# A change to a kernel

A Trainium2 kernel in raw Bass. Each change is traced through the code before it is run; then its result is given, and at the end why.

## The inputs

The reference program's inputs, by name, type and shape:

~~~text
dense_ctx: float32 [512, 16]
ids: int32 [512, 39]
tbl_0: float32 [125000, 16]
tbl_1: float32 [125000, 16]
tbl_2: float32 [125000, 16]
tbl_3: float32 [12500, 16]
tbl_4: float32 [12500, 16]
tbl_5: float32 [12500, 16]
tbl_6: float32 [125000, 16]
tbl_7: float32 [12500, 16]
tbl_8: float32 [125000, 16]
tbl_9: float32 [12500, 16]
tbl_10: float32 [1250, 16]
tbl_11: float32 [12500, 16]
tbl_12: float32 [125000, 16]
tbl_13: float32 [1000, 16]
tbl_14: float32 [12500, 16]
tbl_15: float32 [125000, 16]
tbl_16: float32 [12500, 16]
tbl_17: float32 [125000, 16]
tbl_18: float32 [125000, 16]
tbl_19: float32 [125000, 16]
tbl_20: float32 [125000, 16]
tbl_21: float32 [125000, 16]
tbl_22: float32 [125000, 16]
tbl_23: float32 [125000, 16]
tbl_24: float32 [1250, 16]
tbl_25: float32 [1000, 16]
tbl_26: float32 [1250, 16]
tbl_27: float32 [1000, 16]
tbl_28: float32 [1000, 16]
tbl_29: float32 [12500, 16]
tbl_30: float32 [12500, 16]
tbl_31: float32 [1000, 16]
tbl_32: float32 [1000, 16]
tbl_33: float32 [1000, 16]
tbl_34: float32 [1250, 16]
tbl_35: float32 [1000, 16]
tbl_36: float32 [1000, 16]
tbl_37: float32 [1000, 16]
tbl_38: float32 [12500, 16]
W_top1: float32 [400, 512]
b_top1: float32 [512]
W_top2: float32 [512, 256]
b_top2: float32 [256]
W_top3: float32 [256, 1]
L0_rec_W0: float32 [128, 1521]
L0_rec_b0: float32 [128]
L0_rec_W1: float32 [128, 4992]
L0_rec_b1: float32 [128]
L0_rec_W2: float32 [128, 4992]
L0_rec_b2: float32 [128]
~~~

## The kernel

This version passes the check below.

~~~python
from contextlib import ExitStack
import concourse.bass as bass
from concourse import mybir
B, F, D, H = 512, 39, 16, 128
P = 128
COLS = 512
TILES_PER_GROUP = COLS // P
GROUPS = B * D // COLS
TILES = GROUPS * TILES_PER_GROUP
GB = COLS // D
TB = P // D
GROUP_ROWS = GB * F
GATHERS = -(-GROUP_ROWS // P)
ROW_PARTS = -(-GROUP_ROWS // GATHERS)
SLOT_ROWS = ROW_PARTS * GATHERS
J1 = F + 1
COPIES = P // F
PAIRS = COPIES * F
BLOCKS = -(-(F // 2 + 1) // COPIES)
REP_ROWS = PAIRS + BLOCKS - 1
UNITS = COLS // H
CHUNKS = -(-F // UNITS)
WIDTH = [min(UNITS, F - UNITS * c) for c in range(CHUNKS)]
T_BANKS = 5
ACT_CHUNKS = [0, 1, 3, 5, 7, 9]
DVE_CHUNKS = [c for c in range(CHUNKS) if c not in ACT_CHUNKS]
NA, ND = len(ACT_CHUNKS), len(DVE_CHUNKS)
SLOTS = F - ND * UNITS + 1
SLOT = {c: UNITS * i for i, c in enumerate(ACT_CHUNKS)}
PARTNER = dict(zip(DVE_CHUNKS, ACT_CHUNKS))
B1_SLOT = SLOTS - 1
HALF = SLOTS // 2
LEFT = (HALF, 6, 3, 2)
BEHIND = 2
SECOND_SLOTS = 3
SLOT_USES = (BLOCKS - 1) // SECOND_SLOTS
RED = 4
X0_LOADS = COPIES + 1
W2_LOADS = [(0, SLOTS), (SLOTS, F)]
SPLIT_J = 30
W2_PIECES = [(0, 6), (6, 12), (12, SLOTS), (SLOTS, SPLIT_J)]
SPLIT_G_SLOTS = 3
SMALL_LOADS = 7 + TILES_PER_GROUP
WARM_UP = (5, 3, 0, 2)
WT1_LOADS = 3
PIECES = [(0, 3), (3, 4)]
TOP1, TOP2 = 512, 256
M1, M2 = TOP1 // P, TOP2 // P
FORM_AT = [6 + 4 * b for b in range(BLOCKS)]
PAIR_AT = [p + 5 for p in FORM_AT]
X0T_AT = 8
AHEAD = 2
GATHERS_EARLY = 3
GATHERS_AT = (3, 1, 3, 0)
G_AT = 2
G_COPY_AT = 5
BIAS_AT = 5
X1_LO_AT = 36
X1_LO_LAST_AT = 2
Z0_AT = 4
SUM_AT = (1, 3, 5, 7)
def tower_program(nc, ids, starts, table, dense_t, pair_a, pair_b, w1, w2, b0, b1, b2,
                  top1, top_b1, top2, top_b2, top3, identity, sample_mask, out):
    f32, f32r, i32 = mybir.dt.float32, mybir.dt.float32r, mybir.dt.int32
    ALU = mybir.AluOpType
    ACT = mybir.ActivationFunctionType
    AX = mybir.AxisListType
    ctx = ExitStack()
    with ctx:
        def sb(name, shape, dt=f32):
            return ctx.enter_context(nc.sbuf_tensor(name, shape, dt))
        def pb(name, shape):
            return ctx.enter_context(nc.psum_tensor(name, shape, f32))
        def sem(name):
            return ctx.enter_context(nc.semaphore(name))
        ids_all = sb("ids_all", [ROW_PARTS, GROUPS * GATHERS], i32)
        table_at = sb("table_at", [ROW_PARTS, GATHERS], i32)
        idx = sb("idx", [ROW_PARTS, GATHERS], i32)
        emb = sb("emb", [ROW_PARTS, GATHERS * D])
        emb_dram = nc.dram_tensor("emb_scratch", (GROUPS * ROW_PARTS, GATHERS * D), f32, kind="Internal").ap()
        rep = sb("rep", [REP_ROWS, COLS])
        shared = sb("shared", [P, 4, COLS])
        first = shared[0:PAIRS, SECOND_SLOTS, :]
        second = shared[0:PAIRS, 0:SECOND_SLOTS, :]
        x0t = sb("x0t", [P, TILES_PER_GROUP, J1])
        diag = sb("diag", [P, TILES_PER_GROUP, J1, TB])
        pairs = sb("pairs", [PAIRS, 2, COLS])
        x1 = sb("x1", [P, COLS])
        x1_hi = sb("x1_hi", [P, COLS], f32r)
        x1_lo = sb("x1_lo", [P, COLS], f32r)
        prod = sb("prod", [P, TILES_PER_GROUP, SLOTS, H])
        x2 = sb("x2", [P, 2, H])
        G = sb("G", [P, J1, B])
        w1_hi = sb("w1_hi", [P, F * H], f32r)
        w1_lo = sb("w1_lo", [P, F * H], f32r)
        w_pair = sb("w_pair", [PAIRS, BLOCKS * H])
        ident = sb("ident", [F, F])
        mask = sb("mask", [P, TB])
        z0 = sb("z0", [P, B])
        bias = sb("bias", [P, 2 + M1 + M2])
        bias16 = sb("bias16", [P, 1])
        wt1 = shared
        dense = sb("dense", [D, B])
        w3 = sb("w3", [P, M2])
        flat_g = G[:, :, :].rearrange("p j b -> p (j b)")
        w1_raw = flat_g[:, 0:F * H]
        at = F * H
        pair_a_raw = flat_g[0:PAIRS, at:at + BLOCKS * H]
        at += BLOCKS * H
        pair_b_raw = flat_g[0:PAIRS, at:at + BLOCKS * H]
        at = SPLIT_J * H
        w2_hi, w2_lo = w1_hi[:, 0:at], w1_lo[:, 0:at]
        g_hi = [w1_hi[:, at:at + B], w1_hi[:, at + B:at + 2 * B], x1_hi[:, :]]
        g_lo = [w1_lo[:, at:at + B], w1_lo[:, at + B:at + 2 * B], x1_lo[:, :]]
        flat_p = prod[:, :, :, :].rearrange("p a j h -> p (a j h)")
        w2_raw = flat_p[:, 0:F * H]
        at = F * H
        wt2 = flat_p[:, at:at + M1 * TOP2].rearrange("p (c n) -> p c n", c=M1)
        at += M1 * TOP2
        h1 = flat_p[:, at:at + M1 * B].rearrange("p (c n) -> p c n", c=M1)
        at += M1 * B
        h2 = flat_p[:, at:at + M2 * B].rearrange("p (c n) -> p c n", c=M2)
        at += M2 * B
        z2 = flat_p[:, at:at + B]
        y = flat_p[0:1, at + B:at + 2 * B]
        t_bank = [pb(f"t_bank{i}", [P, COLS]) for i in range(T_BANKS)]
        x0t_bank = pb("x0t_bank", [P, COLS])
        x1_bank = pb("x1_bank", [P, COLS])
        small_bank = pb("small_bank", [P, COLS])
        h1_bank = [x1_bank, x0t_bank, t_bank[2], t_bank[3]]
        h2_bank = [t_bank[1], t_bank[4]]
        g_psum = small_bank[:, 0:TB * J1].rearrange("p (j b) -> p j b", b=TB)
        x0t_psum = x0t_bank[:, 0:TILES_PER_GROUP * F].rearrange("p (s f) -> p s f", f=F)
        ids_loaded = sem("ids_loaded")
        w_loaded = sem("w_loaded")
        small_loaded = sem("small_loaded")
        ones_set = sem("ones_set")
        bias16_ready = sem("bias16_ready")
        index_ready = sem("index_ready")
        gathered = sem("gathered")
        emb_stored = sem("emb_stored")
        w_split_hi = sem("w_split_hi")
        w_split_lo = sem("w_split_lo")
        w_pair_ready = sem("w_pair_ready")
        x0_loaded = sem("x0_loaded")
        first_ready = sem("first_ready")
        second_ready = [sem(f"second_ready{i}") for i in range(SECOND_SLOTS)]
        x0t_mm = sem("x0t_mm")
        x0t_ready = sem("x0t_ready")
        pair_ready = sem("pair_ready")
        pair_mm = sem("pair_mm")
        x1_ready = sem("x1_ready")
        x1_hi_ready = sem("x1_hi_ready")
        x1_lo_ready = sem("x1_lo_ready")
        z0_ready = sem("z0_ready")
        t_mm = sem("t_mm")
        act_scaled = sem("act_scaled")
        dve_scaled = sem("dve_scaled")
        summed = sem("summed")
        folded = [sem(f"folded{i}") for i in range(TILES_PER_GROUP)]
        last_folded = sem("last_folded")
        diag_ready = sem("diag_ready")
        g_mm = sem("g_mm")
        g_copied = sem("g_copied")
        w2_loaded = [sem(f"w2_loaded{i}") for i in range(len(W2_LOADS))]
        w2_hi_ready = sem("w2_hi_ready")
        w2_lo_ready = sem("w2_lo_ready")
        g_hi_ready = sem("g_hi_ready")
        g_lo_ready = sem("g_lo_ready")
        z2_mm = sem("z2_mm")
        z2_ready = sem("z2_ready")
        wt1_loaded = sem("wt1_loaded")
        wt2_loaded = sem("wt2_loaded")
        top_mm = sem("top_mm")
        h_ready = sem("h_ready")
        y_ready = sem("y_ready")
        y_stored = sem("y_stored")
        block = ctx.enter_context(nc.Block())
        def scaled_before(t, c):
            tile, chunk = (t, c - T_BANKS) if c >= T_BANKS else (t - 1, c - T_BANKS + CHUNKS)
            if chunk in ACT_CHUNKS:
                return act_scaled, tile * NA + (ACT_CHUNKS.index(chunk) + 1)
            return dve_scaled, tile * ND + (DVE_CHUNKS.index(chunk) + 1)
        @block.sync
        def _(sp):
            sp.dma_start(ids_all[:, :], ids).then_inc(ids_loaded, 16)
            sp.dma_start(table_at[:, :], starts).then_inc(ids_loaded, 16)
            sp.dma_start(pair_a_raw, pair_a).then_inc(w_loaded, 16)
            sp.dma_start(pair_b_raw, pair_b).then_inc(w_loaded, 16)
            sp.dma_start(w1_raw, w1).then_inc(w_loaded, 16)
            for slot in range(TILES_PER_GROUP):
                sp.dma_start(prod[:, slot, B1_SLOT, :], b1.to_broadcast([P, H])).then_inc(small_loaded, 16)
            sp.dma_start(mask[:, :], sample_mask).then_inc(small_loaded, 16)
            sp.dma_start(ident[:, :], identity).then_inc(small_loaded, 16)
            sp.dma_start(bias[:, 0:1], b0).then_inc(small_loaded, 16)
            sp.dma_start(bias[:, 1:2], b2).then_inc(small_loaded, 16)
            sp.dma_start(bias[:, 2:2 + M1], top_b1).then_inc(small_loaded, 16)
            sp.dma_start(bias[:, 2 + M1:], top_b2).then_inc(small_loaded, 16)
            sp.dma_start(w3[:, :], top3).then_inc(small_loaded, 16)
            emb_rows = emb_dram.rearrange("p (i d) -> (p i) d", d=D)
            def store_rows(g):
                sp.wait_ge(gathered, (g + 1) * (16 * GATHERS))
                sp.dma_start(emb_dram[bass.ds(g * ROW_PARTS, ROW_PARTS), :], emb[:, :]).then_inc(emb_stored, 16)
            def load_x0(g, at_once):
                sp.wait_ge(emb_stored, (g + 1) * 16)
                src = emb_rows[bass.ds(g * SLOT_ROWS, GROUP_ROWS), :].rearrange("(b f) d -> f b d", f=F)
                for row in range(0, REP_ROWS, F):
                    n = min(F, REP_ROWS - row)
                    if row == 0 or at_once:
                        sp.dma_start(rep[row:row + n, :].rearrange("f (b d) -> f b d", d=D), src[0:n]).then_inc(x0_loaded, 16)
                    else:
                        if row == F:
                            sp.wait_ge(x0_loaded, g * (16 * X0_LOADS) + 16)
                        sp.dma_start(rep[row:row + n, :], rep[0:n, :]).then_inc(x0_loaded, 16)
            def factors(g):
                sp.wait_ge(x0_loaded, (g + 1) * (16 * X0_LOADS))
                for i in range(COPIES):
                    row = -i * BLOCKS % F
                    sp.dma_start(shared[i * F:(i + 1) * F, SECOND_SLOTS, :], rep[row:row + F, :]).then_inc(first_ready, 16)
                for b in range(1, BLOCKS):
                    if b > SECOND_SLOTS:
                        sp.wait_ge(pair_ready, g * BLOCKS + (b + 1 - SECOND_SLOTS))
                    k = (b - 1) % SECOND_SLOTS
                    sp.dma_start(second[:, k, :], rep[b:b + PAIRS, :]).then_inc(second_ready[k], 16)
            store_rows(0)
            load_x0(0, at_once=True)
            factors(0)
            def next_group(g, at_once):
                sp.wait_ge(pair_ready, g * BLOCKS)
                sp.wait_ge(x0t_mm, g)
                store_rows(g)
                load_x0(g, at_once)
                factors(g)
            next_group(1, at_once=True)
            with sp.Fori(2, GROUPS) as g:
                next_group(g, at_once=False)
            sp.wait_ge(pair_ready, GROUPS * BLOCKS)
            sp.dma_start(wt1[:, 0:3, :], top1[0:3 * P, :].rearrange("(c p) n -> p c n", p=P)).then_inc(wt1_loaded, 16)
            sp.dma_start(wt1[0:D, 3, :], top1[3 * P:, :]).then_inc(wt1_loaded, 16)
            sp.dma_start(dense[:, :], dense_t).then_inc(wt1_loaded, 16)
            for i, (a, b) in enumerate(W2_LOADS):
                sp.wait_ge(summed, (TILES - TILES_PER_GROUP + i + 1) * RED)
                sp.dma_start(w2_raw[:, a * H:b * H], w2[:, a * H:b * H]).then_inc(w2_loaded[i], 16)
            sp.wait_ge(summed, TILES * RED)
            sp.dma_start(wt2, top2.rearrange("(c p) n -> p c n", p=P)).then_inc(wt2_loaded, 16)
            sp.wait_ge(y_ready, 1)
            sp.dma_start(out.rearrange("b o -> o b"), y).then_inc(y_stored, 16)
            sp.wait_ge(y_stored, 16)
        @block.gpsimd
        def _(pool):
            pool.memset(x0t[:, :, :], 1.0).then_inc(ones_set, 1)
            pool.wait_ge(ids_loaded, 16 * 2)
            def index(g, first=False):
                if not first:
                    pool.wait_ge(gathered, g * (16 * GATHERS))
                pool.tensor_tensor(idx[:, :], ids_all[:, bass.ds(g * GATHERS, GATHERS)], table_at[:, :],
                                   ALU.add).then_inc(index_ready, 1)
                pool.wait_ge(index_ready, g + 1)
                if not first:
                    pool.wait_ge(emb_stored, g * 16)
            def gather(i):
                pool.indirect_dma_start(
                    out=emb[:, i * D:(i + 1) * D], out_offset=None, in_=table,
                    in_offset=bass.IndirectOffsetOnAxis(ap=idx[:, i:i + 1], axis=0),
                ).then_inc(gathered, 16)
            def diagonal(t, slot, first):
                pool.wait_ge(x0t_ready, t + 1)
                if not first:
                    pool.wait_ge(g_mm, t - TILES_PER_GROUP + 1)
                pool.tensor_tensor(
                    diag[:, slot, :, :],
                    x0t[:, slot, :].unsqueeze(2).to_broadcast([P, J1, TB]),
                    mask[:, :].unsqueeze(1).to_broadcast([P, J1, TB]), ALU.mult).then_inc(diag_ready, 1)
            def scaled(t):
                pool.wait_ge(act_scaled, (t + 1) * NA)
                pool.wait_ge(dve_scaled, (t + 1) * ND)
            def fold(slot):
                pool.dma_start(prod[:, slot, 0:HALF, :].rearrange("p j h -> p (j h)"),
                               prod[:, slot, HALF:, :].rearrange("p j h -> p (j h)"),
                               accum_op=ALU.add).then_inc(folded[slot], 16)
            for g in range(AHEAD):
                index(g, first=g == 0)
                for i in range(GATHERS):
                    gather(i)
            pool.wait_ge(small_loaded, 16 * SMALL_LOADS)
            index(AHEAD)
            for i in range(GATHERS_EARLY):
                gather(i)
            def group(g, first=False, gathers=True, early=True):
                for s in range(TILES_PER_GROUP):
                    t = g * TILES_PER_GROUP + s
                    if early and s == TILES_PER_GROUP - 1:
                        index(g + AHEAD + 1)
                    fold_before = not (first and s == 0)
                    if fold_before:
                        scaled(t - 1)
                    diagonal(t, s, first)
                    if fold_before:
                        fold((s - 1) % TILES_PER_GROUP)
                    if gathers:
                        begin = GATHERS_EARLY + sum(GATHERS_AT[:s])
                        for i in range(begin, begin + GATHERS_AT[s]):
                            gather(i)
                    if early and s == TILES_PER_GROUP - 1:
                        for i in range(GATHERS_EARLY):
                            gather(i)
            group(0, first=True)
            with pool.Fori(1, GROUPS - AHEAD - 1) as g:
                group(g)
            group(GROUPS - AHEAD - 1, early=False)
            group(GROUPS - AHEAD, gathers=False, early=False)
            group(GROUPS - 1, gathers=False, early=False)
        @block.tensor
        def _(pe):
            def pair_product(g, b):
                pe.wait_ge(pair_ready, g * BLOCKS + (b + 1))
                if b == 0 and not (isinstance(g, int) and g == 0):
                    pe.wait_ge(x1_ready, g)
                pe.matmul(x1_bank[:, :], w_pair[:, b * H:(b + 1) * H], pairs[:, b % 2, :],
                          start=b == 0, stop=b == BLOCKS - 1).then_inc(pair_mm, 1)
            def transpose_x0(g, first):
                if first:
                    pe.wait_ge(x0_loaded, 16 * X0_LOADS)
                for s in range(TILES_PER_GROUP):
                    mm = pe.transpose(x0t_psum[:, s, :], rep[0:F, s * P:(s + 1) * P], ident[:, :])
                mm.then_inc(x0t_mm, 1)
            def g_product(t, slot):
                pe.wait_ge(summed, (t + 1) * RED)
                pe.wait_ge(diag_ready, t + 1)
                if not (isinstance(t, int) and t == 0):
                    pe.wait_ge(g_copied, t)
                pe.matmul(small_bank[:, 0:TB * J1], x2[:, slot % 2, :],
                          diag[:, slot, :, :].rearrange("p j b -> p (j b)"),
                          start=True, stop=True).then_inc(g_mm, 1)
            def t_chunk(t, s, c, first_tile, then_x0t):
                if then_x0t is not None:
                    pe.wait_ge(x0_loaded, (then_x0t + 1) * (16 * X0_LOADS))
                    pe.wait_ge(x0t_ready, then_x0t * TILES_PER_GROUP)
                if not (first_tile and c < T_BANKS):
                    pe.wait_ge(*scaled_before(t, c))
                cols = slice(c * COLS, c * COLS + WIDTH[c] * H)
                acc = t_bank[c % T_BANKS][:, 0:WIDTH[c] * H]
                hi, lo = x1_hi[:, s * P:(s + 1) * P], x1_lo[:, s * P:(s + 1) * P]
                pe.matmul(acc, hi, w1_hi[:, cols], start=True, stop=False)
                pe.matmul(acc, hi, w1_lo[:, cols], start=False, stop=False)
                pe.matmul(acc, lo, w1_hi[:, cols], start=False, stop=True).then_inc(t_mm, 1)
            def group(g, first=False, last=False):
                for s in range(TILES_PER_GROUP):
                    t = g * TILES_PER_GROUP + s
                    pe.wait_ge(x1_lo_ready, g * len(PIECES) + (1 if s < 3 else 2))
                    for c in range(CHUNKS):
                        p = s * CHUNKS + c
                        t_chunk(t, s, c, first and s == 0, g + 1 if p == X0T_AT and not last else None)
                        if c == G_AT and not (first and s <= BEHIND):
                            g_product(t - BEHIND - 1, (s - BEHIND - 1) % TILES_PER_GROUP)
                        if not last:
                            if p == X0T_AT:
                                transpose_x0(g + 1, False)
                            if p in PAIR_AT:
                                pair_product(g + 1, PAIR_AT.index(p))
            def warm_up(n):
                for _ in range(n):
                    pe.matmul(t_bank[T_BANKS - 1][:, :], w_pair[:, 0:P], w_pair[:, 0:COLS], start=True, stop=True)
            pe.wait_ge(w_pair_ready, 1)
            warm_up(WARM_UP[0])
            pe.wait_ge(small_loaded, 16 * SMALL_LOADS)
            transpose_x0(0, True)
            warm_up(WARM_UP[1])
            for b in range(BLOCKS):
                pair_product(0, b)
                warm_up(WARM_UP[2])
            warm_up(WARM_UP[3])
            pe.wait_ge(w_split_lo, 1)
            group(0, first=True)
            with pe.Fori(1, GROUPS - 1) as g:
                group(g)
            group(GROUPS - 1, last=True)
            g_product(TILES - 3, 1)
            def first_layer(m, rows, weights, features, start=False, stop=False):
                return pe.matmul(h1_bank[m][:, :], wt1[0:rows, weights, m * P:(m + 1) * P], features,
                                 start=start, stop=stop)
            pe.wait_ge(wt1_loaded, 16 * WT1_LOADS)
            pe.wait_ge(z0_ready, GROUPS)
            for m in range(M1):
                if m == 2:
                    pe.wait_ge(act_scaled, TILES * NA)
                    pe.wait_ge(dve_scaled, TILES * ND)
                if m == M1 - 1:
                    g_product(TILES - 2, 2)
                first_layer(m, P, 0, z0[:, :], start=True)
                first_layer(m, D, 3, dense[:, :])
            g_product(TILES - 1, 3)
            z2_bank = t_bank[0][:, :]
            pe.wait_ge(g_copied, TILES)
            for loaded in w2_loaded:
                pe.wait_ge(loaded, 16)
            for j in range(SPLIT_J, F):
                pe.matmul(z2_bank, w2_raw[:, j * H:(j + 1) * H], G[:, j, :], start=j == SPLIT_J, stop=False)
            for m in range(M1):
                first_layer(m, P, 1, G[:, F, :])
            for j in range(SPLIT_J):
                for i, (begin, end) in enumerate(W2_PIECES):
                    if j == begin:
                        pe.wait_ge(w2_lo_ready, i + 1)
                pe.wait_ge(g_hi_ready, j + 1)
                hi, lo, slot = w2_hi[:, j * H:(j + 1) * H], w2_lo[:, j * H:(j + 1) * H], j % SPLIT_G_SLOTS
                pe.matmul(z2_bank, hi, g_hi[slot], start=False, stop=False)
                pe.matmul(z2_bank, lo, g_hi[slot], start=False, stop=False)
                pe.wait_ge(g_lo_ready, j + 1)
                pe.matmul(z2_bank, hi, g_lo[slot], start=False, stop=j == SPLIT_J - 1).then_inc(z2_mm, 1)
            pe.wait_ge(z2_ready, 1)
            for m in range(M1):
                first_layer(m, P, 2, z2, stop=True).then_inc(top_mm, 1)
            pe.wait_ge(wt2_loaded, 16)
            for m in range(M2):
                for c in range(M1):
                    pe.wait_ge(h_ready, c + 1)
                    mm = pe.matmul(h2_bank[m][:, :], wt2[:, c, m * P:(m + 1) * P], h1[:, c, :],
                                   start=c == 0, stop=c == M1 - 1)
                mm.then_inc(top_mm, 1)
            for m in range(M2):
                pe.wait_ge(h_ready, M1 + m + 1)
                mm = pe.matmul(small_bank[0:1, :], w3[:, m:m + 1], h2[:, m, :], start=m == 0, stop=m == M2 - 1)
            mm.then_inc(top_mm, 1)
        @block.scalar
        def _(act):
            def copy_x0t(g, s, first):
                t = g * TILES_PER_GROUP + s
                act.wait_ge(x0t_mm, g + 1)
                if not first:
                    prev = t - TILES_PER_GROUP
                    act.wait_ge(act_scaled, (prev + 1) * NA)
                    act.wait_ge(dve_scaled, (prev + 1) * ND)
                    act.wait_ge(diag_ready, prev + 1)
                act.activation(x0t[:, s, 0:F], x0t_psum[:, s, :], ACT.Copy).then_inc(x0t_ready, 1)
            def bias_x1(g, first):
                act.wait_ge(pair_mm, (g + 1) * BLOCKS)
                if not first:
                    act.wait_ge(x1_lo_ready, g * len(PIECES))
                    act.wait_ge(z0_ready, g)
                act.activation(x1[:, :], x1_bank[:, :], ACT.Identity, bias=bias[:, 0:1]).then_inc(x1_ready, 1)
            def split_x1_hi(g, i, first):
                a, b = PIECES[i]
                act.wait_ge(x1_ready, g + 1)
                if not first:
                    act.wait_ge(t_mm, (g - 1) * (TILES_PER_GROUP * CHUNKS) + b * CHUNKS)
                act.activation(x1_hi[:, a * P:b * P], x1[:, a * P:b * P], ACT.Copy).then_inc(x1_hi_ready, 1)
            def copy_g(t, g, s):
                act.wait_ge(g_mm, t + 1)
                act.activation(G[:, :, bass.ds(g * GB + s * TB, TB)], g_psum, ACT.Copy).then_inc(g_copied, 1)
            def scale_chunk(t, s, c, first):
                act.wait_ge(t_mm, t * CHUNKS + (c + 1))
                if c == ACT_CHUNKS[0]:
                    act.wait_ge(x0t_ready, t + 1)
                    if not first:
                        act.wait_ge(summed, (t - TILES_PER_GROUP + 1) * RED)
                for u in range(WIDTH[c]):
                    j = c * UNITS + u
                    last = act.activation(prod[:, s, SLOT[c] + u, :], t_bank[c % T_BANKS][:, u * H:(u + 1) * H],
                                          ACT.Copy, scale=x0t[:, s, j:j + 1])
                last.then_inc(act_scaled, 1)
            def group(g, first=False, last=False):
                for s in range(TILES_PER_GROUP):
                    t = g * TILES_PER_GROUP + s
                    for c in ACT_CHUNKS:
                        scale_chunk(t, s, c, first)
                        if s == 0 and c == ACT_CHUNKS[1]:
                            split_x1_hi(g, 1, first)
                        if c == 0:
                            if s > 0 and not last:
                                copy_x0t(g + 1, s - 1, False)
                            if s == 0 and not first:
                                copy_x0t(g, TILES_PER_GROUP - 1, False)
                        if c == G_COPY_AT and not (first and s <= BEHIND):
                            copy_g(t - BEHIND - 1, g if s > BEHIND else g - 1, (s - BEHIND - 1) % TILES_PER_GROUP)
                        if not last:
                            if s == 3 and c == BIAS_AT:
                                bias_x1(g + 1, False)
                                split_x1_hi(g + 1, 0, False)
            act.wait_ge(w_loaded, 16 * 3)
            act.activation(w1_hi[:, :], w1_raw, ACT.Copy).then_inc(w_split_hi, 1)
            act.wait_ge(ones_set, 1)
            act.wait_ge(small_loaded, 16 * SMALL_LOADS)
            for s in range(TILES_PER_GROUP):
                copy_x0t(0, s, True)
            bias_x1(0, True)
            split_x1_hi(0, 0, True)
            group(0, first=True)
            with act.Fori(1, GROUPS - 1) as g:
                group(g)
            group(GROUPS - 1, last=True)
            copy_g(TILES - 3, GROUPS - 1, 1)
            def split_w2_hi(i):
                begin, end = W2_PIECES[i]
                for k, (a, b) in enumerate(W2_LOADS):
                    if a <= begin < b:
                        act.wait_ge(w2_loaded[k], 16)
                cols = slice(begin * H, end * H)
                act.activation(w2_hi[:, cols], w2_raw[:, cols], ACT.Copy).then_inc(w2_hi_ready, 1)
            act.wait_ge(t_mm, TILES * CHUNKS)
            for i in range(3):
                split_w2_hi(i)
            copy_g(TILES - 2, GROUPS - 1, 2)
            split_w2_hi(3)
            copy_g(TILES - 1, GROUPS - 1, 3)
            act.wait_ge(g_copied, TILES)
            for j in range(SPLIT_J):
                if j >= SPLIT_G_SLOTS:
                    act.wait_ge(z2_mm, j - SPLIT_G_SLOTS + 1)
                act.activation(g_hi[j % SPLIT_G_SLOTS], G[:, j, :], ACT.Copy).then_inc(g_hi_ready, 1)
            act.wait_ge(bias16_ready, 1)
            act.wait_ge(z2_mm, SPLIT_J)
            act.activation(z2, t_bank[0][:, :], ACT.Identity, bias=bias16[:, 0:1]).then_inc(z2_ready, 1)
            for m in range(M1):
                act.wait_ge(top_mm, m + 1)
                act.activation(h1[:, m, :], h1_bank[m][:, :], ACT.Relu, bias=bias[:, 2 + m:3 + m]).then_inc(h_ready, 1)
            for m in range(M2):
                act.wait_ge(top_mm, M1 + m + 1)
                act.activation(h2[:, m, :], h2_bank[m][:, :], ACT.Relu,
                               bias=bias[:, 2 + M1 + m:3 + M1 + m]).then_inc(h_ready, 1)
            act.wait_ge(top_mm, M1 + M2 + 1)
            act.activation(y, small_bank[0:1, :], ACT.Copy).then_inc(y_ready, 1)
        @block.vector
        def _(dve):
            def form_pairs(g, b, at_start):
                if b == 0:
                    dve.wait_ge(first_ready, (g + 1) * (16 * COPIES))
                else:
                    k = (b - 1) % SECOND_SLOTS
                    dve.wait_ge(second_ready[k], g * (16 * SLOT_USES) + 16 * ((b - 1) // SECOND_SLOTS + 1))
                if not (at_start and b < 2):
                    dve.wait_ge(pair_mm, g * BLOCKS + max(b - 1, 0))
                dve.tensor_tensor(pairs[:, b % 2, :], first, rep[0:PAIRS, :] if b == 0 else second[:, k, :],
                                  ALU.mult).then_inc(pair_ready, 1)
            def split_x1_lo(g, i):
                a, b = PIECES[i]
                dve.wait_ge(x1_hi_ready, g * len(PIECES) + (i + 1))
                dve.tensor_tensor(x1_lo[:, a * P:b * P], x1[:, a * P:b * P], x1_hi[:, a * P:b * P],
                                  ALU.subtract).then_inc(x1_lo_ready, 1)
            def scale_chunk(t, s, c):
                partner = PARTNER[c]
                dve.wait_ge(t_mm, t * CHUNKS + (c + 1))
                dve.wait_ge(act_scaled, t * NA + (ACT_CHUNKS.index(partner) + 1))
                for u in range(UNITS):
                    j = c * UNITS + u
                    unit = prod[:, s, SLOT[partner] + u, :]
                    last = dve.scalar_tensor_tensor(unit, t_bank[c % T_BANKS][:, u * H:(u + 1) * H],
                                                    x0t[:, s, j:j + 1], unit, ALU.mult, ALU.add)
                last.then_inc(dve_scaled, 1)
            def sum_z0(g):
                dve.wait_ge(x1_ready, g + 1)
                dve.tensor_reduce(z0[:, bass.ds(g * GB, GB)], x1[:, :].rearrange("p (b d) -> p b d", d=D),
                                  AX.X, ALU.add).then_inc(z0_ready, 1)
            def fold_last(t, slot):
                dve.wait_ge(act_scaled, (t + 1) * NA)
                dve.wait_ge(dve_scaled, (t + 1) * ND)
                dve.tensor_tensor(prod[:, slot, 0:HALF, :], prod[:, slot, 0:HALF, :], prod[:, slot, HALF:, :],
                                  ALU.add).then_inc(last_folded, 1)
            def sum_over_j(t, g, slot, i, by_dve=False):
                if i > 0:
                    dve.wait_ge(summed, t * RED + i)
                elif by_dve:
                    dve.wait_ge(last_folded, 1)
                else:
                    dve.wait_ge(folded[slot], (g + 1) * 16)
                n = LEFT[i] // 2
                left, right = prod[:, slot, 0:n, :], prod[:, slot, LEFT[i] - n:LEFT[i], :]
                out = left
                if i == RED - 1:
                    if not (isinstance(t, int) and t < 2):
                        dve.wait_ge(g_mm, t - 1)
                    out = x2[:, slot % 2, :].unsqueeze(1)
                dve.tensor_tensor(out, left, right, ALU.add).then_inc(summed, 1)
            def group(g, first=False, last=False):
                for s in range(TILES_PER_GROUP):
                    t = g * TILES_PER_GROUP + s
                    for c in range(CHUNKS):
                        p = s * CHUNKS + c
                        if c in DVE_CHUNKS:
                            scale_chunk(t, s, c)
                        if not last:
                            if p in FORM_AT:
                                form_pairs(g + 1, FORM_AT.index(p), False)
                            if p == X1_LO_AT:
                                split_x1_lo(g + 1, 0)
                        if p == X1_LO_LAST_AT:
                            split_x1_lo(g, 1)
                        if p == Z0_AT:
                            sum_z0(g)
                        if c in SUM_AT and not (first and s < BEHIND):
                            sum_over_j(t - BEHIND, g if s >= BEHIND else g - 1, (s - BEHIND) % TILES_PER_GROUP,
                                       SUM_AT.index(c))
            dve.wait_ge(w_loaded, 16 * 3)
            dve.tensor_tensor(w_pair[:, :], pair_a_raw, pair_b_raw, ALU.add).then_inc(w_pair_ready, 1)
            dve.wait_ge(w_split_hi, 1)
            dve.tensor_tensor(w1_lo[:, :], w1_raw, w1_hi[:, :], ALU.subtract).then_inc(w_split_lo, 1)
            dve.wait_ge(small_loaded, 16 * SMALL_LOADS)
            dve.tensor_scalar(bias16[:, :], bias[:, 1:2], float(D), None, ALU.mult).then_inc(bias16_ready, 1)
            for b in range(BLOCKS):
                form_pairs(0, b, True)
            split_x1_lo(0, 0)
            group(0, first=True)
            with dve.Fori(1, GROUPS - 1) as g:
                group(g)
            group(GROUPS - 1, last=True)
            for i in range(RED):
                sum_over_j(TILES - 2, GROUPS - 1, 2, i)
            fold_last(TILES - 1, 3)
            for i in range(RED):
                sum_over_j(TILES - 1, GROUPS - 1, 3, i, by_dve=True)
            def split_w2_lo(i):
                begin, end = W2_PIECES[i]
                cols = slice(begin * H, end * H)
                dve.wait_ge(w2_hi_ready, i + 1)
                dve.tensor_tensor(w2_lo[:, cols], w2_raw[:, cols], w2_hi[:, cols],
                                  ALU.subtract).then_inc(w2_lo_ready, 1)
            for i in range(3):
                split_w2_lo(i)
            for j in range(SPLIT_J):
                if j == 3:
                    split_w2_lo(3)
                slot = j % SPLIT_G_SLOTS
                dve.wait_ge(g_hi_ready, j + 1)
                dve.tensor_tensor(g_lo[slot], G[:, j, :], g_hi[slot], ALU.subtract).then_inc(g_lo_ready, 1)
def kernel(**inputs):
    import numpy as np
    import concourse.bacc as _bacc
    from concourse.bass_utils import run_bass_kernel_spmd as _run
    w0 = np.asarray(inputs["L0_rec_W0"]).reshape(H, F, F)
    def in_blocks(w, keep):
        wide = np.concatenate([w, w], axis=0)
        wide = np.ascontiguousarray(np.concatenate([wide, wide], axis=1))
        out = np.zeros((BLOCKS, COPIES, F, H), w.dtype)
        for b in range(BLOCKS):
            for i in range(COPIES):
                if keep(b + i * BLOCKS):
                    out[b, i] = wide[-i * BLOCKS % F:, b:].diagonal()[:, 0:F].T
        return out.reshape(BLOCKS, PAIRS, H).transpose(1, 0, 2).reshape(PAIRS, BLOCKS * H)
    def by_k(w):
        return np.ascontiguousarray(np.asarray(w).reshape(H, F, H).transpose(2, 1, 0)).reshape(H, F * H)
    sample_mask = np.repeat(np.eye(TB, dtype=np.float32), D, axis=0)
    tables = [np.asarray(inputs[f"tbl_{f}"]) for f in range(F)]
    start = np.cumsum([0] + [t.shape[0] for t in tables[:-1]])
    starts = np.zeros(SLOT_ROWS, np.int32)
    starts[:GROUP_ROWS] = np.tile(start, GB)
    ids = np.asarray(inputs["ids"]).reshape(GROUPS, GROUP_ROWS)
    padding = np.zeros((GROUPS, SLOT_ROWS - GROUP_ROWS), ids.dtype)
    ids = np.concatenate([ids, padding], axis=1).reshape(GROUPS, ROW_PARTS, GATHERS).transpose(1, 0, 2)
    arrays = {
        "ids": np.ascontiguousarray(ids).reshape(ROW_PARTS, GROUPS * GATHERS),
        "starts": starts.reshape(ROW_PARTS, GATHERS),
        "table": np.concatenate(tables),
        "dense_t": np.ascontiguousarray(np.asarray(inputs["dense_ctx"]).T),
        "pair_a": in_blocks(w0.transpose(1, 2, 0), lambda shift: 2 * shift < F),
        "pair_b": in_blocks(w0.transpose(2, 1, 0), lambda shift: 0 < 2 * shift < F),
        "w1": by_k(inputs["L0_rec_W1"]),
        "w2": by_k(inputs["L0_rec_W2"]),
        "b0": np.asarray(inputs["L0_rec_b0"]).reshape(H, 1),
        "b1": np.asarray(inputs["L0_rec_b1"]).reshape(1, H),
        "b2": np.asarray(inputs["L0_rec_b2"]).reshape(H, 1),
        "top1": np.ascontiguousarray(inputs["W_top1"]),
        "top_b1": np.ascontiguousarray(np.asarray(inputs["b_top1"]).reshape(M1, P).T),
        "top2": np.ascontiguousarray(inputs["W_top2"]),
        "top_b2": np.ascontiguousarray(np.asarray(inputs["b_top2"]).reshape(M2, P).T),
        "top3": np.ascontiguousarray(np.asarray(inputs["W_top3"]).reshape(M2, P).T),
        "identity": np.eye(F, dtype=np.float32),
        "sample_mask": sample_mask,
    }
    nc = _bacc.Bacc("TRN2", target_bir_lowering=False, num_devices=1)
    aps = {n: nc.dram_tensor(f"in_{n}", a.shape, mybir.dt.from_np(a.dtype), kind="ExternalInput").ap()
           for n, a in arrays.items()}
    out = nc.dram_tensor("out_y", (B, 1), mybir.dt.float32, kind="ExternalOutput").ap()
    tower_program(nc, out=out, **aps)
    r = _run(nc, [{f"in_{n}": a for n, a in arrays.items()}], core_ids=[0])
    return r.results[0]["out_y"]
~~~

## The check

Each version is built for the chip and then run in the instruction-level simulator with its race detector on. The run must end, and the outputs must be finite and agree with the reference within bounds. A version can fail by a data race, a semaphore race, a deadlock, NaN or inf, wrong values, a read of memory that it has not written, or a refusal by the build. The simulator fills memory that was never written with NaN and refuses most reads of bytes that still belong to an earlier tile. The race detector takes semaphore waits and drains, with what follows from them, as order. Queue order serves between TensorE's matmuls and transposes, except in the row-tile case below; on another engine it does not order a compute instruction's write after an earlier compute instruction's read, whatever the distance. It also counts as data races, when nothing orders them, two engines on one PSUM bank and 32-partition quadrant, reads included; two matmuls from different row tiles of one tiling mode into one bank and quadrant; and two Pool instructions in which different Q7 cores both read or both write the same 16 partitions, the cores being counted from each operand's start partition. A wait on an engine's compute instruction covers its earlier compute instructions. Most reads of SBUF or PSUM bytes last written under another tensor's name are refused, padding included.

## Change 1, to the kernel above

~~~diff
--- before.py
+++ after.py
@@ -50,8 +50,8 @@
 PAIR_AT = [p + 5 for p in FORM_AT]
 X0T_AT = 8
 AHEAD = 2
-GATHERS_EARLY = 3
-GATHERS_AT = (3, 1, 3, 0)
+GATHERS_EARLY = 9
+INDEX_TILE = 1
 G_AT = 2
 G_COPY_AT = 5
 BIAS_AT = 5
@@ -75,10 +75,10 @@
             return ctx.enter_context(nc.semaphore(name))
         ids_all = sb("ids_all", [ROW_PARTS, GROUPS * GATHERS], i32)
         table_at = sb("table_at", [ROW_PARTS, GATHERS], i32)
-        idx = sb("idx", [ROW_PARTS, GATHERS], i32)
-        emb = sb("emb", [ROW_PARTS, GATHERS * D])
+        idx = sb("idx", [ROW_PARTS, 2, GATHERS], i32)
+        emb = sb("emb", [ROW_PARTS, 2, GATHERS * D])
         emb_dram = nc.dram_tensor("emb_scratch", (GROUPS * ROW_PARTS, GATHERS * D), f32, kind="Internal").ap()
-        rep = sb("rep", [REP_ROWS, COLS])
+        rep = sb("rep", [REP_ROWS, 2, COLS])
         shared = sb("shared", [P, 4, COLS])
         first = shared[0:PAIRS, SECOND_SLOTS, :]
         second = shared[0:PAIRS, 0:SECOND_SLOTS, :]
@@ -198,42 +198,45 @@
             sp.dma_start(bias[:, 2 + M1:], top_b2).then_inc(small_loaded, 16)
             sp.dma_start(w3[:, :], top3).then_inc(small_loaded, 16)
             emb_rows = emb_dram.rearrange("p (i d) -> (p i) d", d=D)
-            def store_rows(g):
+            def store_rows(g, half):
                 sp.wait_ge(gathered, (g + 1) * (16 * GATHERS))
-                sp.dma_start(emb_dram[bass.ds(g * ROW_PARTS, ROW_PARTS), :], emb[:, :]).then_inc(emb_stored, 16)
-            def load_x0(g, at_once):
+                sp.dma_start(emb_dram[bass.ds(g * ROW_PARTS, ROW_PARTS), :], emb[:, half, :]).then_inc(emb_stored, 16)
+            def load_x0(g, half, at_once):
                 sp.wait_ge(emb_stored, (g + 1) * 16)
                 src = emb_rows[bass.ds(g * SLOT_ROWS, GROUP_ROWS), :].rearrange("(b f) d -> f b d", f=F)
                 for row in range(0, REP_ROWS, F):
                     n = min(F, REP_ROWS - row)
                     if row == 0 or at_once:
-                        sp.dma_start(rep[row:row + n, :].rearrange("f (b d) -> f b d", d=D), src[0:n]).then_inc(x0_loaded, 16)
+                        sp.dma_start(rep[row:row + n, half, :].rearrange("f (b d) -> f b d", d=D), src[0:n]).then_inc(x0_loaded, 16)
                     else:
                         if row == F:
-                            sp.wait_ge(x0_loaded, g * (16 * X0_LOADS) + 16)
-                        sp.dma_start(rep[row:row + n, :], rep[0:n, :]).then_inc(x0_loaded, 16)
-            def factors(g):
-                sp.wait_ge(x0_loaded, (g + 1) * (16 * X0_LOADS))
+                            sp.wait_ge(x0_loaded, (g + 1) * (16 * X0_LOADS) - 16 * (X0_LOADS - 1))
+                        sp.dma_start(rep[row:row + n, half, :], rep[0:n, half, :]).then_inc(x0_loaded, 16)
+            def factors(g, half):
+                if not (isinstance(g, int) and g == 0):
+                    sp.wait_ge(pair_ready, g * BLOCKS)
+                sp.wait_ge(x0_loaded, g * (16 * X0_LOADS) + 16 * X0_LOADS)
                 for i in range(COPIES):
                     row = -i * BLOCKS % F
-                    sp.dma_start(shared[i * F:(i + 1) * F, SECOND_SLOTS, :], rep[row:row + F, :]).then_inc(first_ready, 16)
+                    sp.dma_start(shared[i * F:(i + 1) * F, SECOND_SLOTS, :], rep[row:row + F, half, :]).then_inc(first_ready, 16)
                 for b in range(1, BLOCKS):
                     if b > SECOND_SLOTS:
                         sp.wait_ge(pair_ready, g * BLOCKS + (b + 1 - SECOND_SLOTS))
                     k = (b - 1) % SECOND_SLOTS
-                    sp.dma_start(second[:, k, :], rep[b:b + PAIRS, :]).then_inc(second_ready[k], 16)
-            store_rows(0)
-            load_x0(0, at_once=True)
-            factors(0)
-            def next_group(g, at_once):
-                sp.wait_ge(pair_ready, g * BLOCKS)
-                sp.wait_ge(x0t_mm, g)
-                store_rows(g)
-                load_x0(g, at_once)
-                factors(g)
-            next_group(1, at_once=True)
-            with sp.Fori(2, GROUPS) as g:
-                next_group(g, at_once=False)
+                    sp.dma_start(second[:, k, :], rep[b:b + PAIRS, half, :]).then_inc(second_ready[k], 16)
+            def x0_of(g, half, at_once):
+                if not (isinstance(g, int) and g < 2):
+                    sp.wait_ge(x0t_mm, g - 1)
+                store_rows(g, half)
+                load_x0(g, half, at_once)
+            x0_of(0, 0, at_once=True)
+            factors(0, 0)
+            x0_of(1, 1, at_once=True)
+            with sp.Fori(1, GROUPS - 2, 2) as odd:
+                for g, half in ((odd, 1), (odd + 1, 0)):
+                    factors(g, half)
+                    x0_of(g + 1, 1 - half, at_once=False)
+            factors(GROUPS - 1, 1)
             sp.wait_ge(pair_ready, GROUPS * BLOCKS)
             sp.dma_start(wt1[:, 0:3, :], top1[0:3 * P, :].rearrange("(c p) n -> p c n", p=P)).then_inc(wt1_loaded, 16)
             sp.dma_start(wt1[0:D, 3, :], top1[3 * P:, :]).then_inc(wt1_loaded, 16)
@@ -250,18 +253,18 @@
         def _(pool):
             pool.memset(x0t[:, :, :], 1.0).then_inc(ones_set, 1)
             pool.wait_ge(ids_loaded, 16 * 2)
-            def index(g, first=False):
-                if not first:
-                    pool.wait_ge(gathered, g * (16 * GATHERS))
-                pool.tensor_tensor(idx[:, :], ids_all[:, bass.ds(g * GATHERS, GATHERS)], table_at[:, :],
+            def index(g, half):
+                if not (isinstance(g, int) and g < 2):
+                    pool.wait_ge(gathered, (g - 1) * (16 * GATHERS))
+                pool.tensor_tensor(idx[:, half, :], ids_all[:, bass.ds(g * GATHERS, GATHERS)], table_at[:, :],
                                    ALU.add).then_inc(index_ready, 1)
                 pool.wait_ge(index_ready, g + 1)
-                if not first:
-                    pool.wait_ge(emb_stored, g * 16)
-            def gather(i):
+                if not (isinstance(g, int) and g < 2):
+                    pool.wait_ge(emb_stored, (g - 1) * 16)
+            def gather(i, half):
                 pool.indirect_dma_start(
-                    out=emb[:, i * D:(i + 1) * D], out_offset=None, in_=table,
-                    in_offset=bass.IndirectOffsetOnAxis(ap=idx[:, i:i + 1], axis=0),
+                    out=emb[:, half, i * D:(i + 1) * D], out_offset=None, in_=table,
+                    in_offset=bass.IndirectOffsetOnAxis(ap=idx[:, half, i:i + 1], axis=0),
                 ).then_inc(gathered, 16)
             def diagonal(t, slot, first):
                 pool.wait_ge(x0t_ready, t + 1)
@@ -279,37 +282,37 @@
                                prod[:, slot, HALF:, :].rearrange("p j h -> p (j h)"),
                                accum_op=ALU.add).then_inc(folded[slot], 16)
             for g in range(AHEAD):
-                index(g, first=g == 0)
+                index(g, g)
                 for i in range(GATHERS):
-                    gather(i)
+                    gather(i, g)
             pool.wait_ge(small_loaded, 16 * SMALL_LOADS)
-            index(AHEAD)
+            index(AHEAD, 0)
             for i in range(GATHERS_EARLY):
-                gather(i)
-            def group(g, first=False, gathers=True, early=True):
+                gather(i, 0)
+            def group(g, half, first=False, gathers=True, early=True):
                 for s in range(TILES_PER_GROUP):
                     t = g * TILES_PER_GROUP + s
-                    if early and s == TILES_PER_GROUP - 1:
-                        index(g + AHEAD + 1)
+                    if early and s == INDEX_TILE:
+                        index(g + AHEAD + 1, 1 - half)
                     fold_before = not (first and s == 0)
                     if fold_before:
                         scaled(t - 1)
                     diagonal(t, s, first)
                     if fold_before:
                         fold((s - 1) % TILES_PER_GROUP)
-                    if gathers:
-                        begin = GATHERS_EARLY + sum(GATHERS_AT[:s])
-                        for i in range(begin, begin + GATHERS_AT[s]):
-                            gather(i)
-                    if early and s == TILES_PER_GROUP - 1:
-                        for i in range(GATHERS_EARLY):
-                            gather(i)
-            group(0, first=True)
-            with pool.Fori(1, GROUPS - AHEAD - 1) as g:
-                group(g)
-            group(GROUPS - AHEAD - 1, early=False)
-            group(GROUPS - AHEAD, gathers=False, early=False)
-            group(GROUPS - 1, gathers=False, early=False)
+                    if gathers and s < INDEX_TILE:
+                        for i in range(GATHERS_EARLY, GATHERS):
+                            gather(i, half)
+                    if early and s >= INDEX_TILE:
+                        for i in range(3 * (s - INDEX_TILE), 3 * (s - INDEX_TILE) + 3):
+                            gather(i, 1 - half)
+            group(0, 0, first=True)
+            with pool.Fori(1, GROUPS - AHEAD - 2, 2) as odd:
+                for g, half in ((odd, 1), (odd + 1, 0)):
+                    group(g, half)
+            group(GROUPS - AHEAD - 1, 1, early=False)
+            group(GROUPS - AHEAD, 0, gathers=False, early=False)
+            group(GROUPS - 1, 1, gathers=False, early=False)
         @block.tensor
         def _(pe):
             def pair_product(g, b):
@@ -318,11 +321,11 @@
                     pe.wait_ge(x1_ready, g)
                 pe.matmul(x1_bank[:, :], w_pair[:, b * H:(b + 1) * H], pairs[:, b % 2, :],
                           start=b == 0, stop=b == BLOCKS - 1).then_inc(pair_mm, 1)
-            def transpose_x0(g, first):
+            def transpose_x0(half, first):
                 if first:
                     pe.wait_ge(x0_loaded, 16 * X0_LOADS)
                 for s in range(TILES_PER_GROUP):
-                    mm = pe.transpose(x0t_psum[:, s, :], rep[0:F, s * P:(s + 1) * P], ident[:, :])
+                    mm = pe.transpose(x0t_psum[:, s, :], rep[0:F, half, s * P:(s + 1) * P], ident[:, :])
                 mm.then_inc(x0t_mm, 1)
             def g_product(t, slot):
                 pe.wait_ge(summed, (t + 1) * RED)
@@ -344,7 +347,7 @@
                 pe.matmul(acc, hi, w1_hi[:, cols], start=True, stop=False)
                 pe.matmul(acc, hi, w1_lo[:, cols], start=False, stop=False)
                 pe.matmul(acc, lo, w1_hi[:, cols], start=False, stop=True).then_inc(t_mm, 1)
-            def group(g, first=False, last=False):
+            def group(g, half, first=False, last=False):
                 for s in range(TILES_PER_GROUP):
                     t = g * TILES_PER_GROUP + s
                     pe.wait_ge(x1_lo_ready, g * len(PIECES) + (1 if s < 3 else 2))
@@ -355,7 +358,7 @@
                             g_product(t - BEHIND - 1, (s - BEHIND - 1) % TILES_PER_GROUP)
                         if not last:
                             if p == X0T_AT:
-                                transpose_x0(g + 1, False)
+                                transpose_x0(1 - half, False)
                             if p in PAIR_AT:
                                 pair_product(g + 1, PAIR_AT.index(p))
             def warm_up(n):
@@ -371,10 +374,11 @@
                 warm_up(WARM_UP[2])
             warm_up(WARM_UP[3])
             pe.wait_ge(w_split_lo, 1)
-            group(0, first=True)
-            with pe.Fori(1, GROUPS - 1) as g:
-                group(g)
-            group(GROUPS - 1, last=True)
+            group(0, 0, first=True)
+            with pe.Fori(1, GROUPS - 2, 2) as odd:
+                for g, half in ((odd, 1), (odd + 1, 0)):
+                    group(g, half)
+            group(GROUPS - 1, 1, last=True)
             g_product(TILES - 3, 1)
             def first_layer(m, rows, weights, features, start=False, stop=False):
                 return pe.matmul(h1_bank[m][:, :], wt1[0:rows, weights, m * P:(m + 1) * P], features,
@@ -522,7 +526,7 @@
             act.activation(y, small_bank[0:1, :], ACT.Copy).then_inc(y_ready, 1)
         @block.vector
         def _(dve):
-            def form_pairs(g, b, at_start):
+            def form_pairs(g, half, b, at_start):
                 if b == 0:
                     dve.wait_ge(first_ready, (g + 1) * (16 * COPIES))
                 else:
@@ -530,7 +534,7 @@
                     dve.wait_ge(second_ready[k], g * (16 * SLOT_USES) + 16 * ((b - 1) // SECOND_SLOTS + 1))
                 if not (at_start and b < 2):
                     dve.wait_ge(pair_mm, g * BLOCKS + max(b - 1, 0))
-                dve.tensor_tensor(pairs[:, b % 2, :], first, rep[0:PAIRS, :] if b == 0 else second[:, k, :],
+                dve.tensor_tensor(pairs[:, b % 2, :], first, rep[0:PAIRS, half, :] if b == 0 else second[:, k, :],
                                   ALU.mult).then_inc(pair_ready, 1)
             def split_x1_lo(g, i):
                 a, b = PIECES[i]
@@ -571,7 +575,7 @@
                         dve.wait_ge(g_mm, t - 1)
                     out = x2[:, slot % 2, :].unsqueeze(1)
                 dve.tensor_tensor(out, left, right, ALU.add).then_inc(summed, 1)
-            def group(g, first=False, last=False):
+            def group(g, half, first=False, last=False):
                 for s in range(TILES_PER_GROUP):
                     t = g * TILES_PER_GROUP + s
                     for c in range(CHUNKS):
@@ -580,7 +584,7 @@
                             scale_chunk(t, s, c)
                         if not last:
                             if p in FORM_AT:
-                                form_pairs(g + 1, FORM_AT.index(p), False)
+                                form_pairs(g + 1, 1 - half, FORM_AT.index(p), False)
                             if p == X1_LO_AT:
                                 split_x1_lo(g + 1, 0)
                         if p == X1_LO_LAST_AT:
@@ -597,12 +601,13 @@
             dve.wait_ge(small_loaded, 16 * SMALL_LOADS)
             dve.tensor_scalar(bias16[:, :], bias[:, 1:2], float(D), None, ALU.mult).then_inc(bias16_ready, 1)
             for b in range(BLOCKS):
-                form_pairs(0, b, True)
+                form_pairs(0, 0, b, True)
             split_x1_lo(0, 0)
-            group(0, first=True)
-            with dve.Fori(1, GROUPS - 1) as g:
-                group(g)
-            group(GROUPS - 1, last=True)
+            group(0, 0, first=True)
+            with dve.Fori(1, GROUPS - 2, 2) as odd:
+                for g, half in ((odd, 1), (odd + 1, 0)):
+                    group(g, half)
+            group(GROUPS - 1, 1, last=True)
             for i in range(RED):
                 sum_over_j(TILES - 2, GROUPS - 1, 2, i)
             fold_last(TILES - 1, 3)
~~~

### Trace

1. Hunks in order.
- Constants: `GATHERS_EARLY` 3 to 9, `GATHERS_AT` gone, `INDEX_TILE = 1` new.
- SBUF: `idx`, `emb` and `rep` each gain a middle dimension of 2.
- sync: `store_rows`, `load_x0` and `factors` take `half`. The `pair_ready` wait moves into `factors`, the `x0t_mm` wait becomes `g - 1`, and the order becomes factors(g), x0_of(g+1). The loop steps by 2.
- gpsimd: `index` waits for `gathered` and `emb_stored` at `g - 1`, and not at all for g < 2. Gathers use a half. `index(g + AHEAD + 1)` moves to s == 1, and the loop steps by 2.
- tensor: `transpose_x0` takes a half; paired loop.
- vector: `form_pairs` takes a half; paired loop. The scalar engine is unchanged.

2. Constants: GROUPS 16, TILES 64, GATHERS 10, ROW_PARTS 125, BLOCKS 7, X0_LOADS 4, REP_ROWS 123, PAIRS 117, CHUNKS 10, SLOTS 24.

3. Does SBUF still hold everything? Bytes per partition:
- ids_all 640, table_at 40, idx 80, emb 1280, rep 4096: 6136.
- shared 8192, x0t 640, diag 5120, pairs 4096: 24184.
- x1 and its halves 6144, prod 49152, x2 1024: 80504.
- G 81920, w1_hi and w1_lo 39936, w_pair 3584: 205944.
- ident 156, mask 32, z0 2048, bias 32, bias16 4, dense 2048, w3 8: 210272.

The limit is about 208 KiB, about 212,800 bytes, so about 2500 bytes remain. Rounding small tensors to 32 bytes would add about 100. It fits.

4. Do the paired loops cover each group once? sync: `Fori(1, 14, 2)` gives odd = 1..13, so factors 1..14 and x0_of 2..15, then `factors(15, 1)`. tensor and vector: groups 1..14, then 15. gpsimd: `Fori(1, 12, 2)` gives odd = 1..11, groups 1..12, then 13, 14, 15. Halves are g % 2 throughout. Coverage is exact.

5. Are all ten gathers issued per group? Inside group g, index(g+3) comes at s=1. Gathers 0..2, 3..5 and 6..8 follow at s=1, 2, 3 into `1 - half`, the parity of g+3. Gather 9 follows at s=0 of group g+1 with that group's own half, again the parity of g+3. Group 13 with `early=False` issues gather 9 of group 15 into half 1. The count is 10 each.

6. Can a `rep` half be overwritten while read? x0_of(g) follows factors(g-1), which holds `pair_ready >= (g-1)*7`. Every pair of group g-2 is formed, so the first and second copies out of that half have landed and the vector read at b=0 is over. The transposes of g-2 are covered by `sp.wait_ge(x0t_mm, g - 1)`. For g=2 these are 7 and 1. x0_of(1) writes a fresh half. Closed.

7. Are the `x0_loaded` counts unambiguous? factors(g) waits for 64(g+1) before x0_of(g+1) issues any load. The wait at row F is 64g+16, with one load outstanding above 64g. The tensor engine's wait for 64(g+2) before transposing g+1 cannot be helped by group g+2, whose loads are issued only after sync passes the same value. Sound.

8. `first` and `second`: factors(g) overwrites them after `pair_ready >= g*7`. For `second_ready[0]`, b=4 is issued after pair 1 was formed, and that pair waited for b=1's copy. One transfer per slot semaphore is pending. Sound.

9. What about `gathered`? The removed lines were `if not first: pool.wait_ge(gathered, g * (16 * GATHERS))`. Index(1) used to wait for 160, so group 1's gathers were issued only after group 0's ten had landed. Now index(1, 1) satisfies `isinstance(g, int) and g < 2` and waits only for `index_ready >= 2`. At start the Pool queue issues gather(0..9, 0), the add, then gather(0..9, 1), and up to twenty indirect DMAs are in flight. All carry `.then_inc(gathered, 16)`.

10. Who waits meanwhile? `store_rows(0, 0)` has `sp.wait_ge(gathered, 160)`, then reads `emb[:, 0, :]`. Possible increments total 320. Can 160 be reached with a group 0 gather unfinished? Each DMA's 16 consists of +1 from each SDMA engine, and engines finish independently. Engines ahead by several gathers contribute group 1 increments while a slower engine still owes group 0 ones. The DMA page of the Trainium skill describes exactly this: two in-flight DMAs sharing a semaphore let the wait pass before the first has landed, and sharing a queue does not order their completion. Nothing else orders group 0's gathers before the store.

11. Does the steady state repair it? index(2, 0) waits for `gathered >= 160` with group 1's gathers also issued, then overwrites `idx` half 0, which unfinished group 0 gathers may still need. In group g at s=1, index(g+3) waits for (g+2)*160 with (g+3)*160 issued; for g=1 that is 480 of 640. So group g+2's gathers may fill the count of group g+1's. The same ambiguity recurs on every trip, for the store and the index alike.

12. Is `emb` reuse itself guarded? Gathers of g wait for `emb_stored >= (g-1)*16`, which covers store g-2, the same half's last reader. Stores do not overlap, since load_x0 waits after each. This guard is sound, though the store it relies on was released by the ambiguous count.

13. Deadlock? index(g+3) at s=1 of group g needs store g+1, issued after factors(g), which needs pairs formed during group g-1 and x0t_mm g. Store g+1 needs its ten gathers, the last issued at s=0 of group g. The Pool wait follows at s=1. No cycle.

14. Operands: `emb[:, half, i*D:(i+1)*D]`, `idx[:, half, i:i+1]` and `rep[0:F, half, ...]` keep partitions in dim 0 with a contiguous last dimension. Legal.

15. Weighing: space, loop coverage, `rep` and `emb` reuse, and progress close. The fault is the shared `gathered` semaphore with two groups' gathers in flight. It is met first at `store_rows(0, 0)`'s wait for 160, or at index(2, 0). The ambiguous wait is the root; the possible data race on `emb` or `idx` follows from it. The forecast is a semaphore race. What speaks for a pass is only that a detector might treat one Pool queue as completing in order.

Verdict before the run: it fails with a semaphore race (chance of passing: 10 in 100).

### Result

The version failed with a semaphore race.

~~~text
SemaphoreRace: SP (I-69) waits for semaphore $106 gathered >= 160, which can be met by Pool (I-253) (incremented it to 16), Pool (I-256) (incremented it to 32), Pool (I-259) (incremented it to 48), Pool (I-262) (incremented it to 64), Pool (I-265) (incremented it to 80), Pool (I-268) (incremented it to 96), Pool (I-271) (incremented it to 112), Pool (I-274) (incremented it to 128), Pool (I-277) (incremented it to 144), Pool (I-280) (incremented it to 160) and also by Pool (I-285) (incremented it to 176), Pool (I-288) (incremented it to 192), Pool (I-291) (incremented it to 208), Pool (I-294) (incremented it to 224), Pool (I-297) (incremented it to 240), Pool (I-300) (incremented it to 256), Pool (I-303) (incremented it to 272), Pool (I-306) (incremented it to 288), Pool (I-309) (incremented it to 304), Pool (I-312) (incremented it to 320): on hardware the wait may pass after either.
~~~

## Trying a fix

Steps 10 and 11 found it: SP (I-69) waits for 160 on `gathered`, while group 1's ten Pool increments, I-285 to I-312, can fill in for group 0's. Each half needs its own semaphore, since the change keeps two groups' gathers in flight.

~~~diff
--- before.py
+++ after.py
@@ -138,5 +138,5 @@
         bias16_ready = sem("bias16_ready")
         index_ready = sem("index_ready")
-        gathered = sem("gathered")
+        gathered = [sem(f"gathered{i}") for i in range(2)]
         emb_stored = sem("emb_stored")
         w_split_hi = sem("w_split_hi")
@@ -200,5 +200,5 @@
             emb_rows = emb_dram.rearrange("p (i d) -> (p i) d", d=D)
             def store_rows(g, half):
-                sp.wait_ge(gathered, (g + 1) * (16 * GATHERS))
+                sp.wait_ge(gathered[half], g * (8 * GATHERS) + (2 - half) * (8 * GATHERS))
                 sp.dma_start(emb_dram[bass.ds(g * ROW_PARTS, ROW_PARTS), :], emb[:, half, :]).then_inc(emb_stored, 16)
             def load_x0(g, half, at_once):
@@ -256,5 +256,5 @@
             def index(g, half):
                 if not (isinstance(g, int) and g < 2):
-                    pool.wait_ge(gathered, (g - 1) * (16 * GATHERS))
+                    pool.wait_ge(gathered[half], (g - 2) * (8 * GATHERS) + (2 - half) * (8 * GATHERS))
                 pool.tensor_tensor(idx[:, half, :], ids_all[:, bass.ds(g * GATHERS, GATHERS)], table_at[:, :],
                                    ALU.add).then_inc(index_ready, 1)
@@ -266,5 +266,5 @@
                     out=emb[:, half, i * D:(i + 1) * D], out_offset=None, in_=table,
                     in_offset=bass.IndirectOffsetOnAxis(ap=idx[:, half, i:i + 1], axis=0),
-                ).then_inc(gathered, 16)
+                ).then_inc(gathered[half], 16)
             def diagonal(t, slot, first):
                 pool.wait_ge(x0t_ready, t + 1)
~~~

Groups 0 and 1 each reach 160 on their own semaphore, groups 2 and 3 each 320. Gathers of g follow `index(g, half)`, which waits for all of g-2 on that semaphore and for the store of g-2, so no later increment can fill either wait. The new risks are the parity arithmetic with loop values and a race hidden so far; the counts of `x0_loaded`, `first_ready` and `emb_stored` look ordered, so a pass is likely. Chance of passing: 88 in 100.

The patched version passed the check.

The pass confirms that counting each half on its own semaphore removes the race; the patched version was not run on a chip. It cures the fault and keeps the change: two groups' gathers may still be in flight, and nothing is given up. The wait in `index` had the same ambiguity and is mended too, but no run tested that hunk alone. The code shows no other place to mend.

## Why change 1 failed

The deciding rule is on the DMA page of the Trainium skill: each SDMA engine posts its own +1 and engines finish independently. The full count of a batch therefore says that its data has landed only if no DMA outside the batch can post to that semaphore before the wait has passed or the batch has finished; the ten gathers of one group may share it. Before the change, the `gathered` wait in `index` held back the next group's gathers.

By that page a chip could be harmed too: the store may read rows of `emb` not yet gathered. That was not run.

The trace in hindsight. The forecast was right. Steps 9 and 10 decided it, and they hold.

Step 13 is false where it says of store g+1's gathers "the last issued at s=0 of group g". Group g+1 is indexed in group g-2, so its gather 9 is issued at s=0 of group g-1. The gather issued at s=0 of group g belongs to group g+2. The absence of a cycle still holds.

Step 11's second ambiguous wait, in `index`, is not named by the message; the patched version has neither it nor the possible `emb` and `idx` race that follows. The pass also bears out steps 3 and 13 on space and progress: the patch leaves the SBUF tensors as they were and only makes the waits on the gathers stricter.

To carry over. When a buffer filled by DMAs is doubled and the wait between two batches is relaxed, check whether both batches can now be in flight on one semaphore whose waits count only the earlier batch.
